# A change to a kernel

A Trainium2 kernel in raw Bass. Each change is traced through the code before it is run; then its result is given, and at the end why.

## The inputs

From the reference program:

~~~python
kernel_name = 'mk_xattn_ffn_d1_seqx_r8_8e9638'
~~~

The reference program's inputs, by name, type and shape:

~~~text
x: float32 [128, 64, 128]
ctx_1024: float32 [128, 64, 128]
L0_xattn_Wq: float32 [128, 128]
L0_xattn_Wk: float32 [128, 128]
L0_xattn_Wv: float32 [128, 128]
L0_ffn_router_w: float32 [128, 8]
L0_ffn_up_w: float32 [8, 128, 512]
L0_ffn_down_w: float32 [8, 512, 128]
~~~

## The kernel

This version passes the check below. Parts that the changes do not touch are left out, as marked.

~~~python
from contextlib import ExitStack
import concourse.bass as bass
from concourse import mybir
F32 = mybir.dt.float32
F32R = mybir.dt.float32r
ALU = mybir.AluOpType
ACT = mybir.ActivationFunctionType
AX = mybir.AxisListType
P = 128
HEADS = 16
TOPK = 4
EPS = 1e-5
E_BASE = 2.718281828459045
def build(nc, x, ctx_in, wq, wk, wv, router_w, up_w, down_w, out):
    NSEQ, SEQ, D = x.shape
    _, _, HID = up_w.shape
    E = router_w.shape[1]
    DH = D // HEADS
    NORM = float(DH) ** -0.5
    PAIR = 2 * SEQ
    TOK = 512
    PAIRS = TOK // PAIR
    G = NSEQ * SEQ // TOK
    S = 2
    J = HEADS // S
    PARTS = 4
    T = HEADS // 2
    CH = HID // P
# ... lines 29 to 41 stand in the diff
    x_v = x.rearrange("(g r b) s d -> g (b s) r d", r=PAIRS, b=2)
    c_v = ctx_in.rearrange("(g r b) s d -> g (b s) r d", r=PAIRS, b=2)
    o_v = out.rearrange("(g r b) s d -> g (b s) r d", r=PAIRS, b=2)
    with ExitStack() as stack:
        def sb(name, shape, dt=F32):
            return stack.enter_context(nc.sbuf_tensor(name, shape, dt))
        def ps(name, shape):
            return stack.enter_context(nc.psum_tensor(name, shape, F32))
        def sem(name):
            return stack.enter_context(nc.semaphore(name))
        up_hi = sb("up_hi", [P, E, HID], F32R)
        up_lo = sb("up_lo", [P, E, HID], F32R)
        dn_hi = sb("dn_hi", [P, E, CH, D], F32R)
        dn_lo = sb("dn_lo", [P, E, CH, D], F32R)
        w_hi = sb("w_hi", [P, 3, D], F32R)
        w_lo = sb("w_lo", [P, 3, D], F32R)
# ... lines 58 to 61 left out
        pick = sb("pick", [P, E, P], F32R)
# ... lines 63 to 65 left out
        x_in = sb("x_in", [P, 2, PAIRS, D])
# ... lines 67 to 72 left out
        cT_hi = sb("cT_hi", [P, TOK], F32R)
        cT_lo = sb("cT_lo", [P, TOK], F32R)
        xT_hi = sb("xT_hi", [P, TOK], F32R)
        xT_lo = sb("xT_lo", [P, TOK], F32R)
        q_hi = sb("q_hi", [P, 2, SEQ, PAIRS], F32R)
        q_lo = sb("q_lo", [P, 2, SEQ, PAIRS], F32R)
        k_hi = sb("k_hi", [P, 2, PAIRS, SEQ], F32R)
        k_lo = sb("k_lo", [P, 2, PAIRS, SEQ], F32R)
        v_sb = sb("v_sb", [P, PAIRS, 2, DH * T])
        q_rows = sb("q_rows", [P, J, 2 * SEQ, PAIRS], F32R)
        k_rows = sb("k_rows", [P, J, S, PAIRS, SEQ], F32R)
        v_rows = sb("v_rows", [P, PAIRS, 2, 2, (DH + 1) * T])
        row_max = sb("row_max", [P, HEADS])
# ... lines 86 to 92 stand in the diff
        wT = sb("wT", [P, TOK], F32R)
        logit_max = sb("logit_max", [P, PAIRS])
        logits = sb("logits", [P, PAIRS, E])
        expert_p = sb("expert_p", [P, PAIRS, E])
        above = sb("above", [P, PAIRS, E, E])
        same = sb("same", [P, PAIRS, E, E])
        rank = sb("rank", [P, PAIRS, E])
# ... lines 100 to 105 left out
        h_full = sb("h_full", [P, NH, TOK])
        w_raw = h_full[:].rearrange("p a m -> p (a m)")[:, 0:3 * D].rearrange("p (i d) -> p i d", i=3)
        h_hi = sb("h_hi", [P, NH, TOK], F32R)
        h_lo = sb("h_lo", [P, NH, TOK], F32R)
        wb = sb("wb", [P, TOK])
        prod = sb("prod", [P, 2, TOK])
# ... lines 112 to 114 left out
        p_t = ps("p_t", [P, 512])
        p_m = ps("p_m", [P, 512])
        p_u = ps("p_u", [P, 2, 512])
        p_y = ps("p_y", [P, 2, 512])
        up_loaded = sem("up_loaded")
        dn_loaded = sem("dn_loaded")
        w_loaded = sem("w_loaded")
        x_loaded = sem("x_loaded")
        c_loaded = sem("c_loaded")
        q_placed = sem("q_placed")
        k_placed = sem("k_placed")
        v_placed = sem("v_placed")
# ... lines 127 to 134 stand in the diff
        w_split_done = sem("w_split_done")
        pick_ready = sem("pick_ready")
        var_ready = [sem(f"var_ready_{k}") for k in (1, 2)]
        rstd_ready = [sem(f"rstd_ready_{k}") for k in (1, 2)]
        ln_step = [sem(f"ln_step_{k}") for k in (1, 2)]
        xn_ready = [sem(f"xn_ready_{k}") for k in (1, 2)]
        c_turned = sem("c_turned")
        x_turned = sem("x_turned")
        cT_hi_ready = sem("cT_hi_ready")
        cT_lo_ready = sem("cT_lo_ready")
        xT_hi_ready = sem("xT_hi_ready")
        xT_lo_ready = sem("xT_lo_ready")
        k_made = sem("k_made")
        v_made = sem("v_made")
        q_made = sem("q_made")
        k_hi_ready = sem("k_hi_ready")
        k_lo_ready = sem("k_lo_ready")
        v_ready = sem("v_ready")
        q_hi_ready = sem("q_hi_ready")
        q_lo_ready = sem("q_lo_ready")
# ... lines 155 to 162 left out
        o_read = sem("o_read")
        x1_ready = sem("x1_ready")
# ... lines 165 to 172 left out
        rank_in = sem("rank_in")
        weights_ready = sem("weights_ready")
        wT_turned = sem("wT_turned")
        round_done = sem("round_done")
        compared = sem("compared")
        wT_ready = sem("wT_ready")
        wb_made = sem("wb_made")
# ... lines 180 to 188 stand in the diff
        acc_ready = sem("acc_ready")
        out_turned = sem("out_turned")
        out_ready = sem("out_ready")
        block = stack.enter_context(nc.Block())
        def f32(ap):
# ... lines 194 to 208 stand in the diff
            with eng.Fori(0, (G - 4) // 2) as i:
                step(2 * i + 1, 1, True, True, True)
                step(2 * i + 2, 0, True, True, True)
            step(G - 3, 1, True, True, True)
# ... lines 213 to 225 stand in the diff
        def _(sp):
            for i, w in enumerate((wk, wv, wq)):
                sp.dma_start(w_raw[:, i, :], w).then_inc(w_loaded, 16)
            sp.dma_start(r_raw[:], router_w).then_inc(w_loaded, 16)
            def spread(rows_of, placed):
                for s in range(S):
                    for b in range(2):
                        for part in range(PARTS):
                            row = 2 * PARTS * DH * s + PARTS * DH * b + DH * part
                            to, src = rows_of(s, b, part, slice(row, row + DH))
                            sp.dma_start(f32(to), f32(src[64 * s:64 * s + 64, b, :, :])).then_inc(placed, 16)
            def load_x_c(g, odd):
                if begun(g):
                    sp.wait_ge(c_turned, g)
                sp.dma_start(c_in[:], c_v[g]).then_inc(c_loaded, 16)
                if begun(g, 2):
                    sp.wait_ge(x1_ready, PAIRS * (g - 1))
                sp.dma_start(x_in[:, odd], x_v[g]).then_inc(x_loaded, 16)
# ... lines 244 to 255 stand in the diff
                if slot == Q_OUT + 1:
                    sp.wait_ge(q_hi_ready, g + 1)
# ... lines 258 to 275 stand in the diff
                sp.wait_ge(out_ready, g + 1)
                sp.dma_start(o_v[g], o_sb[:]).then_inc(stored, 16)
            def experts(g, odd, slot):
                if slot == OUT + 1 and begun(g):
                    store(g - 1)
            def drain(g):
                store(g - 1)
                sp.wait_ge(stored, 16 * G)
# ... lines 284 to 290 stand in the diff
            nc.gpsimd.memset(minus_half[:], -0.5)
            nc.gpsimd.memset(e_base[:], E_BASE).then_inc(pool_const, 1)
            pool.wait_ge(pool_const, 4)
            nc.gpsimd.affine_select(out=ident[:], in_=ident[:], compare_op=ALU.not_equal, fill=1.0, base=0,
                                    pattern=[[-1, P]], channel_multiplier=1).then_inc(pool_const, 1)
            nc.gpsimd.affine_select(out=earlier[:], in_=earlier[:], compare_op=ALU.is_gt, fill=0.0, base=0,
                                    pattern=[[1, E], [-1, E]], channel_multiplier=0).then_inc(pool_const, 1)
            nc.gpsimd.affine_select(out=sel, in_=sel, compare_op=ALU.not_equal, fill=1.0, base=0,
                                    pattern=[[-1, E], [0, P]], channel_multiplier=1).then_inc(pool_const, 1)
            pool.wait_ge(pool_const, 7)
            nc.gpsimd.affine_select(out=sel, in_=sel, compare_op=ALU.not_equal, fill=1.0, base=-E,
                                    pattern=[[-1, E], [0, P]], channel_multiplier=1).then_inc(pool_const, 1)
            def inv_root(g, k):
                pool.wait_ge(var_ready[k], g + 1)
                nc.gpsimd.tensor_tensor(rstd[:], var_eps[:], minus_half[:], ALU.pow).then_inc(rstd_ready[k], 1)
# ... lines 306 to 312 stand in the diff
                    r = POWERS.index(slot)
                    pool.wait_ge(logits_read, g + 1)
                    nc.gpsimd.tensor_tensor(expert_p[:, r, :], e_base[:], logits[:, r, :], ALU.pow).then_inc(powers, 1)
                if slot == ROUTE + 3:
                    pool.wait_ge(compared, g + 1)
                    nc.gpsimd.tensor_tensor(same[:], same[:], earlier[:].unsqueeze(1).broadcast_to([P, PAIRS, E, E]),
                                            ALU.mult).then_inc(ties_marked, 1)
                    pool.wait_ge(ties_marked, g + 1)
                    nc.gpsimd.tensor_tensor(above[:], above[:], same[:], ALU.add).then_inc(rank_in, 1)
            def add(g, odd, e):
                pool.wait_ge(prod_ready, E * g + e + 1)
                if e >= 2:
                    pool.wait_ge(acc_ready, (E - 1) * g + e - 1)
                nc.gpsimd.tensor_tensor(acc[:], acc[:], prod[:, e % 2, :], ALU.add).then_inc(acc_ready, 1)
            def experts(g, odd, slot):
                if slot in (0, CH) and begun(g):
                    add(g - 1, 1 - odd, E - 2 + slot // CH)
# ... lines 330 to 339 stand in the diff
                add(g - 1, 1, E - 2)
                add(g - 1, 1, E - 1)
            by_group(pool, front, back, experts, drain)
        @block.scalar
        def _(act):
            def front(g, odd, slot):
                if slot == TURN_C:
                    act.wait_ge(c_turned, g + 1)
                    nc.scalar.copy(cT_hi[:], p_t[:]).then_inc(cT_hi_ready, 1)
# ... lines 349 to 371 stand in the diff
                        act.wait_ge(shifted, PAIRS * g + r + 1)
                        nc.scalar.activation(probs[:, r, :, :], probs[:, r, :, :], ACT.Exp, scale=NORM).then_inc(exp_done, 1)
                if EXP + 3 <= slot < EXP + 1 + PAIRS:
                    r = slot - EXP - 1
                    act.wait_ge(turned, PAIRS * g + r + 1)
                    act.wait_ge(av_done, PAIRS * g + r)
                    nc.scalar.copy(probsT[:].rearrange("p t m -> p (t m)"),
                                   p_s[:].rearrange("p s m -> p (s m)")).then_inc(pT_ready, 1)
                if slot == TURN_X2:
                    act.wait_ge(x2_turned, g + 1)
                    nc.scalar.copy(x2_hi[:, odd, :], p_t[:]).then_inc(x2_hi_ready, 1)
            def spread_weight(g, e):
                act.wait_ge(wb_made, E * g + e + 1)
                if e or begun(g):
                    act.wait_ge(prod_ready, E * g + e)
                nc.scalar.copy(wb[:], p_y[:, (e + 1) % 2, :]).then_inc(wb_ready, 1)
            def experts(g, odd, slot):
                if slot % CH == 2:
                    if slot > CH:
                        spread_weight(g, slot // CH - 1)
                    elif begun(g):
                        spread_weight(g - 1, E - 1)
                if slot == W_TURN + 1:
                    act.wait_ge(wT_turned, g + 1)
                    nc.scalar.copy(wT[0:2 * E, :], p_m[0:2 * E, :]).then_inc(wT_ready, 1)
                act.wait_ge(up_done, U * g + slot + 1)
# ... lines 398 to 423 stand in the diff
                w = w.rearrange("p (t h d) -> p h d t", h=2, d=DH) if i == 1 else w.rearrange("p (j s d) -> p s d j", s=S, d=DH)
                to = lambda t: t[:, i, :].rearrange("p (a b c) -> p a b c", a=2, b=DH)
                nc.vector.tensor_copy(to(w_hi), w).then_inc(w_step, 1)
                dve.wait_ge(w_step, i + 1)
                nc.vector.tensor_tensor(to(w_lo), w, f32(to(w_hi)), ALU.subtract).then_inc(w_split_done, 1)
            nc.vector.tensor_copy(r_hi[:], r_raw[:]).then_inc(w_step, 1)
# ... lines 430 to 443 stand in the diff
                i.then_inc(ln_step[k], 1)
                dve.wait_ge(ln_step[k], 2 * g + 1)
                nc.vector.memset(var_eps[:], 0.0)
                for r in range(PAIRS):
                    i = nc.vector.bn_aggr(mean_var[:, r, :], stats[:, r, :])
                i.then_inc(ln_step[k], 1)
                dve.wait_ge(ln_step[k], 2 * g + 2)
                nc.vector.tensor_scalar(var_eps[:], mean_var[:, :, 1], EPS, None, ALU.add).then_inc(var_ready[k], 1)
            def normalise(g, k, src):
                dve.wait_ge(rstd_ready[k], g + 1)
                for r in range(PAIRS):
                    i = nc.vector.tensor_scalar(xn[:, r, :], src[:, r, :], mean_var[:, r, 0:1], rstd[:, r:r + 1],
                                                ALU.subtract, ALU.mult)
                i.then_inc(xn_ready[k], 1)
            def front(g, odd, slot):
                if slot == NORM1:
                    dve.wait_ge(x_loaded, 16 * (g + 1))
                    moments(g, 0, x_in[:, odd])
                if slot == NORM1 + 3:
                    if begun(g, 2):
                        dve.wait_ge(x2_turned, g - 1)
                    normalise(g, 0, x_in[:, odd])
                if slot == TURN_C:
                    dve.wait_ge(cT_hi_ready, g + 1)
                    nc.vector.tensor_tensor(cT_lo[:], p_t[:], f32(cT_hi[:]), ALU.subtract).then_inc(cT_lo_ready, 1)
# ... lines 469 to 475 stand in the diff
                            out=k_lo[:, b, :, :], in0=p_t[:].rearrange("p (r b k) -> p b r k", b=2, k=SEQ)[:, b, :, :],
# ... lines 477 to 488 stand in the diff
                    r = slot // SCORE_EVERY
                    sc = p_s[:].rearrange("p s (j k) -> p (s j) k", k=SEQ)
                    if slot % SCORE_EVERY == 0:
                        dve.wait_ge(scores_ready, PAIRS * g + r + 1)
                        nc.vector.tensor_reduce(row_max[:], sc, AX.X, ALU.max).then_inc(max_ready, 1)
                    else:
                        dve.wait_ge(max_ready, PAIRS * g + r + 1)
                        nc.vector.tensor_tensor(probs[:, r, :, :], sc, row_max[:].unsqueeze(2).broadcast_to([P, HEADS, SEQ]),
                                                ALU.subtract).then_inc(shifted, 1)
                if slot == EXP:
                    for r in range(2):
                        dve.wait_ge(turned, PAIRS * g + r + 1)
                        if r or begun(g):
                            dve.wait_ge(av_done, PAIRS * g + r)
                        nc.vector.tensor_copy(probsT[:].rearrange("p t m -> p (t m)"),
                                              p_s[:].rearrange("p s m -> p (s m)")).then_inc(pT_ready, 1)
                if slot == EXP or EXP + 2 < slot < EXP + 2 + PAIRS:
                    r = max(slot - EXP - 2, 0)
                    dve.wait_ge(av_done, PAIRS * g + r + 1)
                    o = p_m[:, 0:T * 4 * (DH + 1)].rearrange("p (t b h d) -> p b t h d", t=T, b=2, h=2)
                    inv = inv_sum[:].rearrange("p (t h) -> p t h", h=2)
                    for b in range(2):
                        rows = slice(64 * b, 64 * b + 64)
# ... lines 512 to 525 stand in the diff
                if slot == NORM2 + 1:
                    dve.wait_ge(x_turned, g + 1 + beside)
                    normalise(g, 1, x1[:, odd])
                if slot == TURN_X2:
                    dve.wait_ge(x2_hi_ready, g + 1)
                    nc.vector.tensor_tensor(x2_lo[:, odd, :], p_t[:], f32(x2_hi[:, odd, :]), ALU.subtract).then_inc(x2_lo_ready, 1)
                if slot == ROUTE + 1:
                    dve.wait_ge(logits_ready, g + 1)
                    lg = p_m[:, 0:PAIRS * E].rearrange("p (r e) -> p r e", e=E)
                    nc.vector.tensor_reduce(logit_max[:], lg, AX.X, ALU.max).then_inc(route_step, 1)
                    dve.wait_ge(route_step, 6 * g + 1)
                    nc.vector.tensor_tensor(logits[:], lg, logit_max[:].unsqueeze(2).broadcast_to([P, PAIRS, E]),
                                            ALU.subtract).then_inc(logits_read, 1)
                if slot == ROUTE + 2:
# ... lines 540 to 544 left out
                if slot == ROUTE + 5:
                    dve.wait_ge(rank_in, g + 1)
                    nc.vector.tensor_reduce(rank[:], above[:], AX.X, ALU.add).then_inc(route_step, 1)
                if slot == ROUTE + 7:
                    dve.wait_ge(powers, PAIRS * (g + 1))
                    dve.wait_ge(route_step, 6 * g + 2)
                    nc.vector.scalar_tensor_tensor(out=w_sel[:].rearrange("p r e -> p (r e)"), in0=rank[:].rearrange("p r e -> p (r e)"),
                                                   scalar=TOPK - 0.5, in1=expert_p[:].rearrange("p r e -> p (r e)"),
# ... lines 553 to 559 stand in the diff
                    nc.vector.tensor_tensor(w_norm[:], w_sel[:], w_inv[:].unsqueeze(2).broadcast_to([P, PAIRS, E]),
                                            ALU.mult).then_inc(route_step, 1)
                    dve.wait_ge(route_step, 6 * g + 6)
                    nc.vector.tensor_copy(w_round[:], w_norm[:]).then_inc(round_done, 1)
                    dve.wait_ge(round_done, g + 1)
                    nc.vector.tensor_copy(w_split[:, :, 0, :], f32(w_round[:]))
                    nc.vector.tensor_tensor(w_split[:, :, 1, :], w_norm[:], f32(w_round[:]), ALU.subtract).then_inc(weights_ready, 1)
            def weigh(g, odd, e):
                dve.wait_ge(down_done, U * g + CH * (e + 1))
# ... lines 569 to 571 left out
                elif e in (1, 2) and begun(g):
                    dve.wait_ge(acc_ready, (E - 1) * g)
                to = acc[:] if e == 0 else prod[:, e % 2, :]
                nc.vector.tensor_tensor(to, p_y[:, e % 2, :], wb[:], ALU.mult).then_inc(prod_ready, 1)
            def residual(g, odd):
                dve.wait_ge(out_turned, g + 1)
                if begun(g):
                    dve.wait_ge(stored, 16 * g)
                nc.vector.tensor_tensor(o_sb[:].rearrange("p r d -> p (r d)"), p_t[:],
                                        x1[:, odd].rearrange("p r d -> p (r d)"), ALU.add).then_inc(out_ready, 1)
            def experts(g, odd, slot):
                first = not begun(g)
                if slot % CH == 3:
                    if slot > CH:
                        weigh(g, odd, slot // CH - 1)
# ... lines 587 to 603 stand in the diff
                weigh(g - 1, 1, E - 1)
                residual(g - 1, 1)
            by_group(dve, front, back, experts, drain)
        @block.tensor
        def _(pe):
            pe.wait_ge(w_loaded, 64)
            pe.wait_ge(pool_const, 5)
            for i in range(3):
                mm = nc.tensor.transpose(p_m[:, i * D:(i + 1) * D], w_raw[:, i, :], ident[:])
            mm.then_inc(w_turned, 1)
            pe.wait_ge(w_split_done, 4)
            def three(out, lhs_hi, lhs_lo, rhs_hi, rhs_lo, start=True, stop=True):
                nc.tensor.matmul(out, lhs_hi, rhs_hi, start=start, stop=False)
                nc.tensor.matmul(out, lhs_hi, rhs_lo, start=False, stop=False)
                return nc.tensor.matmul(out, lhs_lo, rhs_hi, start=False, stop=stop)
            def turn(bank, src):
                for r in range(4):
                    mm = nc.tensor.transpose(bank[:, r * P:(r + 1) * P], src[:, r, :], ident[:])
                return mm
            def front(g, odd, slot):
                if slot == TURN_C:
                    pe.wait_ge(c_loaded, 16 * (g + 1))
                    if begun(g, 2):
                        pe.wait_ge(x2_hi_ready, g - 1)
                        pe.wait_ge(x2_lo_ready, g - 1)
# ... lines 629 to 654 stand in the diff
                    if r == 0:
                        if begun(g):
                            pe.wait_ge(pT_ready, PAIRS * g)
                        pe.wait_ge(k_placed, 16 * 2 * S * PARTS * (g + 1))
                        pe.wait_ge(q_placed, 16 * 2 * S * PARTS * (g + 1))
                    else:
                        pe.wait_ge(shifted, PAIRS * g + r)
                    for j in range(J):
                        mm = nc.tensor.matmul(p_s[:, j // 4, j % 4 * S * SEQ:(j % 4 + 1) * S * SEQ], q_rows[:, j, :, r],
                                              k_rows[:, j, :, r, :], start=True, stop=True)
                    mm.then_inc(scores_ready, 1)
                if EXP + 2 <= slot < EXP + 2 + PAIRS:
                    r = slot - EXP - 2
# ... lines 668 to 675 stand in the diff
                    w = 4 * (DH + 1)
                    for t in range(T):
                        mm = nc.tensor.matmul(p_m[:, t * w:(t + 1) * w], probsT[:, t, :], vr[:, :, :, t], start=True, stop=True)
                    mm.then_inc(av_done, 1)
                if EXP + 1 <= slot < EXP + 1 + PAIRS:
                    r = slot - EXP - 1
                    if r == 0:
                        pe.wait_ge(shifted, PAIRS * (g + 1))
                    pe.wait_ge(exp_done, PAIRS * g + r + 1)
                    for t in range(T):
                        mm = nc.tensor.transpose(p_s[:, t // 4, t % 4 * P:(t % 4 + 1) * P],
                                                 probs[:, r, 2 * t:2 * t + 2, :].rearrange("p h k -> p (h k)"), ident[:])
                    mm.then_inc(turned, 1)
# ... lines 689 to 696 stand in the diff
                    pe.wait_ge(x2_lo_ready, g + 1)
                    pe.wait_ge(o_read, PAIRS * (g + 1))
                    for r in range(PAIRS):
                        tok = slice(r * P, (r + 1) * P)
                        mm = three(p_m[:, r * E:(r + 1) * E], x2_hi[:, odd, tok], x2_lo[:, odd, tok], r_hi[:], r_lo[:])
# ... lines 702 to 711 stand in the diff
                three(p_y[:, e % 2, :], dn_hi[:, e, c, :], dn_lo[:, e, c, :], h_hi[:, unit % NH, :], h_lo[:, unit % NH, :],
                      start=(c == 0), stop=(c == CH - 1)).then_inc(down_done, 1)
            def turn_out(g, odd):
                pe.wait_ge(acc_ready, (E - 1) * (g + 1))
                turn(p_t, acc[:].rearrange("p (r m) -> p r m", r=PAIRS)).then_inc(out_turned, 1)
            def spread_weight(g, odd, e):
                if e == 0:
                    pe.wait_ge(wT_ready, g + 1)
                if e or begun(g):
                    pe.wait_ge(prod_ready, E * g + e)
                nc.tensor.matmul(p_y[:, (e + 1) % 2, :], pick[:, e, :], wT[:], start=True, stop=True).then_inc(wb_made, 1)
            def experts(g, odd, slot):
                first = not begun(g)
                e, c = slot // CH, slot % CH
                if slot == 0:
# ... lines 727 to 738 stand in the diff
                    down(g, slot - LAG)
                elif not first:
                    down(g - 1, U + slot - LAG)
                if c == 1:
                    if e:
                        spread_weight(g, odd, e - 1)
                    elif not first:
                        spread_weight(g - 1, 1 - odd, E - 1)
                if slot == W_TURN:
                    pe.wait_ge(weights_ready, g + 1)
                    for r in range(PAIRS):
                        mm = nc.tensor.transpose(p_m[0:2 * E, r * P:(r + 1) * P],
                                                 w_split[:, r, :, :].rearrange("p a e -> p (a e)"), ident[:])
                    mm.then_inc(wT_turned, 1)
                if slot == OUT and not first:
                    turn_out(g - 1, 1 - odd)
            def drain(g):
                for unit in range(U - LAG, U):
                    down(g - 1, unit)
                    if unit == U - 2:
                        spread_weight(g - 1, 1, E - 1)
                turn_out(g - 1, 1)
            by_group(pe, front, back, experts, drain)
_INS = ['x', 'ctx_1024', 'L0_xattn_Wq', 'L0_xattn_Wk', 'L0_xattn_Wv', 'L0_ffn_router_w', 'L0_ffn_up_w', 'L0_ffn_down_w']
_OUTS = [((128, 64, 128), 'float32')]
def kernel(**inputs):
# ... lines 765 to 774 left out
    for i, (shape, dtype) in enumerate(_OUTS):
# ... lines 776 to 780 left out
~~~

## The check

Each version is built for the chip and then run in the instruction-level simulator with its race detector on. The run must end, and the outputs must be finite and agree with the reference within bounds. A version can fail by a data race, a semaphore race, a deadlock, NaN or inf, wrong values, a read of memory that it has not written, or a refusal by the build. The simulator fills memory that was never written with NaN and refuses most reads of bytes that still belong to an earlier tile.

## Change 1, to the kernel above

~~~diff
--- before.py
+++ after.py
@@ -29,13 +29,15 @@
     U = E * CH
     HALF = PAIRS * SEQ
     LAG = 3
-    TURN_C, NORM1, V_OUT, TURN_X, K_OUT, Q_OUT, V_MOVE = 1, 2, 3, 8, 10, 12, 18
+    TURN_C, NORM1, TURN_X, K_OUT, Q_OUT, V_OUT, V_MOVE = 1, 2, 8, 10, 12, 14, 18
     SCORE_EVERY = 3
     EXP = SCORE_EVERY * PAIRS
-    NORM2, TURN_X2, ROUTE = 18, 21, 23
-    POWERS = (25, 26, 27, 29)
+    NORM2, TURN_X2, ROUTE = 18, 22, 24
+    POWERS = (26, 27, 29, 30)
     W_TURN, OUT = 2, 6
     NH = 4
+    ACT_HI = [slot for slot in range(0, U, 2) if slot != EXP]
+    DVE_HI = [slot for slot in range(U) if slot not in ACT_HI]
     POOL_LOW = [slot for slot in range(U) if (slot % 2 and slot not in POWERS) or slot in (6, 10)]
     DVE_LOW = [slot for slot in range(U) if slot not in POOL_LOW]
     assert PAIR == P and D == P and S * 2 * PARTS * DH == P and G % 2 == 0
@@ -86,7 +88,7 @@
         probs = sb("probs", [P, PAIRS, HEADS, SEQ])
         probsT = sb("probsT", [P, T, P])
         inv_sum = sb("inv_sum", [P, HEADS])
-        att = sb("att", [P, HEADS, DH])
+        att = sb("att", [P, 2, HEADS, DH])
         x1 = sb("x1", [P, 2, PAIRS, D])
         x2_hi = sb("x2_hi", [P, 2, TOK], F32R)
         x2_lo = sb("x2_lo", [P, 2, TOK], F32R)
@@ -127,8 +129,9 @@
         stored = sem("stored")
         pool_const = sem("pool_const")
         zeroed = sem("zeroed")
+        k_zeroed = sem("k_zeroed")
+        v_zeroed = sem("v_zeroed")
         w_turned = sem("w_turned")
-        const_step = sem("const_step")
         w_step = sem("w_step")
         up_split = sem("up_split")
         dn_split = sem("dn_split")
@@ -180,9 +183,9 @@
         wb_ready = sem("wb_ready")
         up_done = sem("up_done")
         h_full_ready = sem("h_full_ready")
-        h_hi_ready = sem("h_hi_ready")
+        h_hi_act = sem("h_hi_act")
         h_hi_dve = sem("h_hi_dve")
-        h_lo_ready = sem("h_lo_ready")
+        h_lo_dve = sem("h_lo_dve")
         h_lo_pool = sem("h_lo_pool")
         down_done = sem("down_done")
         prod_ready = sem("prod_ready")
@@ -194,15 +197,20 @@
             return ap.bitcast(F32)
         def raw_weights():
             return probs[:].rearrange("p r h k -> p (r h k)")
+        def raw_pick():
+            return h_full[:, 2:4, :].rearrange("p a m -> p (a m)")
+        def raw_down():
+            return (probsT[:].rearrange("p t m -> p (t m)"), v_rows[:].rearrange("p r b h c -> p (r b h c)")[:, 0:2 * HID],
+                    x1[:].rearrange("p a r d -> p (a r d)"), prod[:].rearrange("p a m -> p (a m)"))
         def by_group(eng, front, back, experts, drain):
             def step(g, odd, with_experts, with_back, with_front):
                 for slot in range(U):
                     if with_experts:
                         experts(g, odd, slot)
+                    if with_front:
+                        front(g + 2, odd, slot)
                     if with_back:
                         back(g + 1, 1 - odd, slot, with_front)
-                    if with_front:
-                        front(g + 2, odd, slot)
             step(-2, 0, False, False, True)
             step(-1, 1, False, True, True)
             step(0, 0, True, True, True)
@@ -213,13 +221,22 @@
             step(G - 2, 0, True, True, False)
             step(G - 1, 1, True, False, False)
             drain(G)
+        def high_done(eng, g, slot):
+            if slot < 0:
+                g, slot = g - 1, slot + U
+            if slot in ACT_HI:
+                eng.wait_ge(h_hi_act, len(ACT_HI) * g + ACT_HI.index(slot) + 1)
+            else:
+                eng.wait_ge(h_hi_dve, len(DVE_HI) * g + DVE_HI.index(slot) + 1)
         def low_done(eng, g, slot):
             if slot < 0:
                 g, slot = g - 1, slot + U
             if slot in POOL_LOW:
                 eng.wait_ge(h_lo_pool, len(POOL_LOW) * g + POOL_LOW.index(slot) + 1)
             else:
-                eng.wait_ge(h_lo_ready, len(DVE_LOW) * g + DVE_LOW.index(slot) + 1)
+                eng.wait_ge(h_lo_dve, len(DVE_LOW) * g + DVE_LOW.index(slot) + 1)
+        def k_out(g):
+            return K_OUT if begun(g) else TURN_C + 1
         def begun(g, n=1):
             return not isinstance(g, int) or g >= n
         @block.sync
@@ -244,12 +261,14 @@
             def front(g, odd, slot):
                 if slot == 0 and not begun(g):
                     load_x_c(0, 0)
-                    sp.wait_ge(pick_ready, 1)
                     sp.dma_start(raw_weights().rearrange("p (e h) -> p e h", e=E),
                                  up_w.rearrange("e d h -> d e h")).then_inc(up_loaded, 16)
-                if slot == K_OUT + 1:
+                    for i, raw in enumerate(raw_down()):
+                        sp.dma_start(raw.rearrange("p (e c d) -> p e c d", e=2, c=CH),
+                                     down_w[2 * i:2 * i + 2].rearrange("e (c p) d -> p e c d", p=P)).then_inc(dn_loaded, 16)
+                if slot == k_out(g) + 1:
                     if not begun(g):
-                        sp.wait_ge(zeroed, 4)
+                        sp.wait_ge(k_zeroed, 1)
                     sp.wait_ge(k_hi_ready, g + 1)
                     sp.wait_ge(k_lo_ready, g + 1)
                     spread(lambda s, b, part, rows: (k_rows[rows, :, s, :, :], (k_hi, k_lo)[part % 2]), k_placed)
@@ -258,18 +277,17 @@
                     sp.wait_ge(q_lo_ready, g + 1)
                     spread(lambda s, b, part, rows: (q_rows[rows, :, SEQ * b:SEQ * b + SEQ, :], (q_hi, q_lo)[part // 2]), q_placed)
                 if slot == V_MOVE:
+                    if not begun(g):
+                        sp.wait_ge(v_zeroed, 1 + 2 * PAIRS)
                     if begun(g):
                         sp.wait_ge(av_done, PAIRS * g)
+                    sp.wait_ge(v_ready, g + 1)
                     for hp in range(2):
                         for b in range(2):
                             sp.dma_start(v_rows[64 * hp:64 * hp + 64, :, b, hp, 0:DH * T],
                                          v_sb[64 * b:64 * b + 64, :, hp, :]).then_inc(v_placed, 16)
                     if not (isinstance(g, int) and g == G - 1):
                         load_x_c(g + 1, 1 - odd)
-                    if not begun(g):
-                        sp.wait_ge(up_split, 2)
-                        sp.dma_start(raw_weights().rearrange("p (e c d) -> p e c d", e=E, c=CH),
-                                     down_w.rearrange("e (c p) d -> p e c d", p=P)).then_inc(dn_loaded, 16)
             def back(g, odd, slot, beside):
                 pass
             def store(g):
@@ -284,7 +302,7 @@
             by_group(sp, front, back, experts, drain)
         @block.gpsimd
         def _(pool):
-            sel = probs[:, 0, :, :].rearrange("p h k -> p (h k)").rearrange("p (e m) -> p e m", e=E)
+            sel = raw_pick().rearrange("p (e m) -> p e m", e=E)
             nc.gpsimd.memset(ident[:], 0.0).then_inc(pool_const, 1)
             nc.gpsimd.memset(earlier[:], 1.0).then_inc(pool_const, 1)
             nc.gpsimd.memset(sel, 0.0).then_inc(pool_const, 1)
@@ -306,7 +324,14 @@
             def front(g, odd, slot):
                 if slot == NORM1:
                     inv_root(g, 0)
+                    if not begun(g):
+                        nc.gpsimd.memset(f32(k_rows[:]), 0.0).then_inc(k_zeroed, 1)
             def back(g, odd, slot, beside):
+                if slot == EXP + 1 or EXP + 2 < slot < EXP + 2 + PAIRS:
+                    r = max(slot - EXP - 2, 0)
+                    pool.wait_ge(o_read, PAIRS * g + r + 1)
+                    nc.gpsimd.tensor_tensor(x1[:, odd, r, :], x_in[:, odd, r, :], att[:, r % 2].rearrange("p h d -> p (h d)"),
+                                            ALU.add).then_inc(x1_ready, 1)
                 if slot == NORM2:
                     inv_root(g, 1)
                 if slot in POWERS:
@@ -330,10 +355,7 @@
                 if slot % CH == 0 and slot // CH >= 3:
                     add(g, odd, slot // CH - 2)
                 if slot in POOL_LOW:
-                    if slot % 2:
-                        pool.wait_ge(h_hi_dve, U // 2 * g + slot // 2 + 1)
-                    else:
-                        pool.wait_ge(h_hi_ready, U // 2 * g + slot // 2 + 1)
+                    high_done(pool, g, slot)
                     nc.gpsimd.tensor_tensor(h_lo[:, slot % NH, :], h_full[:, slot % NH, :], f32(h_hi[:, slot % NH, :]),
                                             ALU.subtract).then_inc(h_lo_pool, 1)
             def drain(g):
@@ -349,23 +371,17 @@
                 if slot == TURN_X:
                     act.wait_ge(x_turned, g + 1)
                     nc.scalar.copy(xT_hi[:], p_t[:]).then_inc(xT_hi_ready, 1)
-                if slot == V_OUT:
-                    if begun(g):
-                        act.wait_ge(v_placed, 16 * 4 * g)
-                    act.wait_ge(v_made, g + 1)
-                    nc.scalar.activation(v_sb[:].rearrange("p r h c -> p (r h c)"), p_m[:], ACT.Relu).then_inc(v_ready, 1)
-                if slot == K_OUT:
+                if slot == k_out(g):
                     if begun(g):
                         act.wait_ge(k_placed, 16 * 2 * S * PARTS * g)
                     act.wait_ge(k_made, g + 1)
                     nc.scalar.activation(k_hi[:], p_t[:].rearrange("p (r b k) -> p b r k", b=2, k=SEQ),
                                          ACT.Relu).then_inc(k_hi_ready, 1)
-                if slot == Q_OUT:
+                if slot == V_OUT:
                     if begun(g):
-                        act.wait_ge(q_placed, 16 * 2 * S * PARTS * g)
-                    act.wait_ge(q_made, g + 1)
-                    nc.scalar.activation(q_hi[:], p_t[:].rearrange("p (r b k) -> p b k r", b=2, k=SEQ),
-                                         ACT.Relu).then_inc(q_hi_ready, 1)
+                        act.wait_ge(v_placed, 16 * 4 * g)
+                    act.wait_ge(v_made, g + 1)
+                    nc.scalar.activation(v_sb[:].rearrange("p r h c -> p (r h c)"), p_t[:], ACT.Relu).then_inc(v_ready, 1)
             def back(g, odd, slot, beside):
                 if slot == EXP:
                     for r in range(PAIRS):
@@ -398,26 +414,16 @@
                 if slot >= NH or begun(g):
                     low_done(act, g, slot - NH)
                 nc.scalar.activation(h_full[:, slot % NH, :], p_u[:, slot % 2, :], ACT.Gelu_apprx_tanh).then_inc(h_full_ready, 1)
-                if slot % 2 == 0:
+                if slot in ACT_HI:
                     if slot >= NH or begun(g):
                         act.wait_ge(down_done, U * g + slot - NH + 1)
-                    nc.scalar.activation(h_hi[:, slot % NH, :], p_u[:, slot % 2, :], ACT.Gelu_apprx_tanh).then_inc(h_hi_ready, 1)
+                    nc.scalar.activation(h_hi[:, slot % NH, :], p_u[:, slot % 2, :], ACT.Gelu_apprx_tanh).then_inc(h_hi_act, 1)
             def drain(g):
                 spread_weight(g - 1, E - 1)
             by_group(act, front, back, experts, drain)
         @block.vector
         def _(dve):
             nc.vector.memset(f32(q_rows[:]), 0.0).then_inc(zeroed, 1)
-            nc.vector.memset(v_rows[:], 0.0).then_inc(zeroed, 1)
-            nc.vector.memset(f32(wT[:]), 0.0).then_inc(zeroed, 1)
-            nc.vector.memset(f32(k_rows[:]), 0.0).then_inc(zeroed, 1)
-            dve.wait_ge(zeroed, 4)
-            for hp in range(2):
-                for r in range(PAIRS):
-                    nc.vector.memset(v_rows[64 * hp:64 * hp + 64, r, :, hp, DH * T:], 1.0).then_inc(const_step, 1)
-            dve.wait_ge(pool_const, 8)
-            nc.vector.tensor_copy(pick[:].rearrange("p e m -> p (e m)"),
-                                  probs[:, 0, :, :].rearrange("p h k -> p (h k)")).then_inc(pick_ready, 1)
             dve.wait_ge(w_turned, 1)
             for i in range(3):
                 w = p_m[:, i * D:(i + 1) * D]
@@ -430,14 +436,29 @@
             dve.wait_ge(w_step, 4)
             nc.vector.tensor_tensor(r_lo[:], r_raw[:], f32(r_hi[:]), ALU.subtract).then_inc(w_split_done, 1)
             def split_weights():
-                raw = raw_weights()
-                for loaded, hi, lo, done in ((up_loaded, up_hi[:].rearrange("p e h -> p (e h)"), up_lo[:].rearrange("p e h -> p (e h)"), up_split),
-                                             (dn_loaded, dn_hi[:].rearrange("p e c d -> p (e c d)"), dn_lo[:].rearrange("p e c d -> p (e c d)"), dn_split)):
-                    dve.wait_ge(loaded, 16)
-                    nc.vector.tensor_copy(hi, raw).then_inc(done, 1)
-                    dve.wait_ge(done, 1)
-                    nc.vector.tensor_tensor(lo, raw, f32(hi), ALU.subtract).then_inc(done, 1)
-                dve.wait_ge(dn_split, 2)
+                dve.wait_ge(up_loaded, 16)
+                dve.wait_ge(dn_loaded, 64)
+                hi, lo = (w[:].rearrange("p e h -> p (e h)") for w in (up_hi, up_lo))
+                nc.vector.tensor_copy(hi, raw_weights()).then_inc(up_split, 1)
+                dve.wait_ge(up_split, 1)
+                nc.vector.tensor_tensor(lo, raw_weights(), f32(hi), ALU.subtract).then_inc(up_split, 1)
+                for i, raw in enumerate(raw_down()):
+                    hi, lo = (w[:, 2 * i:2 * i + 2].rearrange("p e c d -> p (e c d)") for w in (dn_hi, dn_lo))
+                    nc.vector.tensor_copy(hi, raw).then_inc(dn_split, 1)
+                    dve.wait_ge(dn_split, 2 * i + 1)
+                    nc.vector.tensor_tensor(lo, raw, f32(hi), ALU.subtract).then_inc(dn_split, 1)
+                dve.wait_ge(up_split, 2)
+                dve.wait_ge(dn_split, 8)
+                nc.vector.memset(v_rows[:], 0.0).then_inc(v_zeroed, 1)
+                dve.wait_ge(v_zeroed, 1)
+                for hp in range(2):
+                    for r in range(PAIRS):
+                        nc.vector.memset(v_rows[64 * hp:64 * hp + 64, r, :, hp, DH * T:], 1.0).then_inc(v_zeroed, 1)
+                nc.vector.memset(f32(wT[:]), 0.0).then_inc(zeroed, 1)
+                dve.wait_ge(pool_const, 8)
+                nc.vector.tensor_copy(pick[:].rearrange("p e m -> p (e m)"), raw_pick()).then_inc(pick_ready, 1)
+                dve.wait_ge(pick_ready, 1)
+                dve.wait_ge(zeroed, 2)
             def moments(g, k, src):
                 for r in range(PAIRS):
                     i = nc.vector.bn_stats(stats[:, r, :], src[:, r, :])
@@ -469,7 +490,7 @@
                 if slot == TURN_X:
                     dve.wait_ge(xT_hi_ready, g + 1)
                     nc.vector.tensor_tensor(xT_lo[:], p_t[:], f32(xT_hi[:]), ALU.subtract).then_inc(xT_lo_ready, 1)
-                if slot == K_OUT:
+                if slot == k_out(g):
                     dve.wait_ge(k_hi_ready, g + 1)
                     for b in range(2):
                         i = nc.vector.scalar_tensor_tensor(
@@ -477,12 +498,17 @@
                             scalar=0.0, in1=f32(k_hi[:, b, :, :]), op0=ALU.max, op1=ALU.subtract)
                     i.then_inc(k_lo_ready, 1)
                 if slot == Q_OUT:
+                    if begun(g):
+                        dve.wait_ge(q_placed, 16 * 2 * S * PARTS * g)
+                    dve.wait_ge(q_made, g + 1)
+                    nc.vector.tensor_scalar(q_hi[:].rearrange("p b k r -> p (b k) r"), p_t[:].rearrange("p (r m) -> p m r", r=PAIRS),
+                                            0.0, None, ALU.max).then_inc(q_hi_ready, 1)
                     dve.wait_ge(q_hi_ready, g + 1)
                     nc.vector.scalar_tensor_tensor(
                         out=q_lo[:].rearrange("p b k r -> p (b k) r"), in0=p_t[:].rearrange("p (r m) -> p m r", r=PAIRS),
                         scalar=0.0, in1=f32(q_hi[:]).rearrange("p b k r -> p (b k) r"), op0=ALU.max,
                         op1=ALU.subtract).then_inc(q_lo_ready, 1)
-                if slot == U - 1 and not begun(g):
+                if slot == V_MOVE and not begun(g):
                     split_weights()
             def back(g, odd, slot, beside):
                 if slot < EXP and slot % SCORE_EVERY < 2:
@@ -512,14 +538,13 @@
                         i = nc.vector.reciprocal(inv[rows], o[rows, b, :, :, DH])
                     i.then_inc(sums_ready, 1)
                     dve.wait_ge(sums_ready, PAIRS * g + r + 1)
+                    if r >= 2:
+                        dve.wait_ge(x1_ready, PAIRS * g + r - 1)
                     for b in range(2):
                         rows = slice(64 * b, 64 * b + 64)
-                        i = nc.vector.tensor_tensor(att[rows].rearrange("p (t h) d -> p t h d", h=2), o[rows, b, :, :, 0:DH],
+                        i = nc.vector.tensor_tensor(att[rows, r % 2].rearrange("p (t h) d -> p t h d", h=2), o[rows, b, :, :, 0:DH],
                                                     inv[rows].unsqueeze(3).broadcast_to([64, T, 2, DH]), ALU.mult)
                     i.then_inc(o_read, 1)
-                    dve.wait_ge(o_read, PAIRS * g + r + 1)
-                    nc.vector.tensor_tensor(x1[:, odd, r, :], x_in[:, odd, r, :], att[:].rearrange("p h d -> p (h d)"),
-                                            ALU.add).then_inc(x1_ready, 1)
                 if slot == NORM2:
                     dve.wait_ge(x1_ready, PAIRS * (g + 1))
                     moments(g, 1, x1[:, odd])
@@ -553,7 +578,6 @@
                                                    op0=ALU.is_lt, op1=ALU.mult).then_inc(route_step, 1)
                     dve.wait_ge(route_step, 6 * g + 3)
                     nc.vector.tensor_reduce(w_sum[:], w_sel[:], AX.X, ALU.add).then_inc(route_step, 1)
-                if slot == ROUTE + 8:
                     dve.wait_ge(route_step, 6 * g + 4)
                     nc.vector.reciprocal(w_inv[:], w_sum[:]).then_inc(route_step, 1)
                     dve.wait_ge(route_step, 6 * g + 5)
@@ -587,17 +611,14 @@
                     elif not first:
                         weigh(g - 1, 1 - odd, E - 1)
                 dve.wait_ge(h_full_ready, U * g + slot + 1)
-                if slot % 2:
+                if slot in DVE_HI:
                     if slot >= NH or not first:
                         dve.wait_ge(down_done, U * g + slot - NH + 1)
                     nc.vector.tensor_copy(h_hi[:, slot % NH, :], h_full[:, slot % NH, :]).then_inc(h_hi_dve, 1)
                 if slot in DVE_LOW:
-                    if slot % 2:
-                        dve.wait_ge(h_hi_dve, U // 2 * g + slot // 2 + 1)
-                    else:
-                        dve.wait_ge(h_hi_ready, U // 2 * g + slot // 2 + 1)
+                    high_done(dve, g, slot)
                     nc.vector.tensor_tensor(h_lo[:, slot % NH, :], h_full[:, slot % NH, :], f32(h_hi[:, slot % NH, :]),
-                                            ALU.subtract).then_inc(h_lo_ready, 1)
+                                            ALU.subtract).then_inc(h_lo_dve, 1)
                 if slot == OUT and not first:
                     residual(g - 1, 1 - odd)
             def drain(g):
@@ -629,26 +650,35 @@
                     turn(p_t, c_in).then_inc(c_turned, 1)
                 if slot == TURN_X:
                     pe.wait_ge(xn_ready[0], g + 1)
+                    if begun(g):
+                        pe.wait_ge(cT_hi_ready, g + 1)
+                        pe.wait_ge(cT_lo_ready, g + 1)
+                    else:
+                        pe.wait_ge(k_hi_ready, 1)
+                        pe.wait_ge(k_lo_ready, 1)
                     if begun(g, 3):
                         pe.wait_ge(out_ready, g - 2)
                     turn(p_t, xn).then_inc(x_turned, 1)
-                if slot == V_OUT:
+                if slot == k_out(g):
+                    if begun(g):
+                        pe.wait_ge(xT_hi_ready, g + 1)
+                        pe.wait_ge(xT_lo_ready, g + 1)
                     pe.wait_ge(cT_hi_ready, g + 1)
                     pe.wait_ge(cT_lo_ready, g + 1)
-                    if begun(g, 2):
-                        pe.wait_ge(wT_ready, g - 1)
-                    for r in range(PAIRS):
-                        tok = slice(r * P, (r + 1) * P)
-                        mm = three(p_m[:, tok], cT_hi[:, tok], cT_lo[:, tok], w_hi[:, 1, :], w_lo[:, 1, :])
-                    mm.then_inc(v_made, 1)
-                if slot == K_OUT:
-                    pe.wait_ge(xT_hi_ready, g + 1)
-                    pe.wait_ge(xT_lo_ready, g + 1)
                     three(p_t[:], w_hi[:, 0, :], w_lo[:, 0, :], cT_hi[:], cT_lo[:]).then_inc(k_made, 1)
                 if slot == Q_OUT:
                     pe.wait_ge(k_hi_ready, g + 1)
                     pe.wait_ge(k_lo_ready, g + 1)
+                    pe.wait_ge(xT_hi_ready, g + 1)
+                    pe.wait_ge(xT_lo_ready, g + 1)
                     three(p_t[:], w_hi[:, 2, :], w_lo[:, 2, :], xT_hi[:], xT_lo[:]).then_inc(q_made, 1)
+                if slot == V_OUT:
+                    pe.wait_ge(q_hi_ready, g + 1)
+                    pe.wait_ge(q_lo_ready, g + 1)
+                    for r in range(PAIRS):
+                        tok = slice(r * P, (r + 1) * P)
+                        mm = three(p_t[:, tok], cT_hi[:, tok], cT_lo[:, tok], w_hi[:, 1, :], w_lo[:, 1, :])
+                    mm.then_inc(v_made, 1)
             def back(g, odd, slot, beside):
                 if slot < EXP and slot % SCORE_EVERY == 0:
                     r = slot // SCORE_EVERY
@@ -668,8 +698,6 @@
                     pe.wait_ge(pT_ready, PAIRS * g + r + 1)
                     if r == 0:
                         pe.wait_ge(v_placed, 16 * 4 * (g + 1))
-                        if beside:
-                            pe.wait_ge(v_ready, g + 2)
                     else:
                         pe.wait_ge(o_read, PAIRS * g + r)
                     vr = v_rows[:, r, :, :, :].rearrange("p b h (d t) -> p (b h) d t", t=T)
@@ -689,8 +717,7 @@
                 if slot == TURN_X2:
                     pe.wait_ge(xn_ready[1], g + 1)
                     if beside:
-                        pe.wait_ge(q_hi_ready, g + 2)
-                        pe.wait_ge(q_lo_ready, g + 2)
+                        pe.wait_ge(v_ready, g + 2)
                     turn(p_t, xn).then_inc(x2_turned, 1)
                 if slot == ROUTE:
                     pe.wait_ge(x2_hi_ready, g + 1)
@@ -702,10 +729,7 @@
                     mm.then_inc(logits_ready, 1)
             def down(g, unit):
                 e, c = unit // CH, unit % CH
-                if unit % 2:
-                    pe.wait_ge(h_hi_dve, U // 2 * g + unit // 2 + 1)
-                else:
-                    pe.wait_ge(h_hi_ready, U // 2 * g + unit // 2 + 1)
+                high_done(pe, g, unit)
                 low_done(pe, g, unit)
                 if c == 0 and (e or begun(g)):
                     pe.wait_ge(wb_ready, E * g + e)
@@ -727,12 +751,12 @@
                     pe.wait_ge(x2_lo_ready, g + 1)
                     pe.wait_ge(x2_hi_ready, g + 1)
                     if first:
-                        pe.wait_ge(dn_split, 2)
+                        pe.wait_ge(dn_split, 8)
                 if slot >= 2 or not first:
-                    if slot % 2:
+                    if (slot - 2) % U in ACT_HI:
+                        high_done(pe, g, slot - 2)
+                    else:
                         pe.wait_ge(h_full_ready, U * g + slot - 1)
-                    else:
-                        pe.wait_ge(h_hi_ready, U // 2 * g + slot // 2)
                 hid = slice(c * P, (c + 1) * P)
                 three(p_u[:, slot % 2, :], up_hi[:, e, hid], up_lo[:, e, hid], x2_hi[:, odd, :], x2_lo[:, odd, :]).then_inc(up_done, 1)
                 if slot >= LAG:
~~~

### Trace

1. Hunks in order.
 - Constants: V_OUT 3→14, NORM2 chain shifted (TURN_X2 22, ROUTE 24), POWERS (26,27,29,30), new ACT_HI/DVE_HI.
 - `att` gains a dimension of 2. Semaphores: k_zeroed and v_zeroed come, const_step goes, h_hi/h_lo names change.
 - `raw_pick` lies in h_full[2:4]; `raw_down` lies in probsT, v_rows, x1 and prod. `by_group` runs front before back.
 - `high_done`, `low_done` and `k_out` helpers.
 - SP: four dn loads at slot 0; k_zeroed, v_zeroed and v_ready waits.
 - Pool: sel moves; k_rows memset; x1 add.
 - ACT: V reads p_t, and the Q step goes.
 - DVE: the `v_rows` and `wT` start-up memsets move into split_weights, now at slot 18; q_hi is made here; att is doubled; the ROUTE+8 work moves to ROUTE+7.
 - PE: V goes to p_t, K order and waits change, AV loses its v_ready wait, and the hi counters change.

2. Sizes. probs is 4·16·64 = 4096 = E·HID, so E=8, HID=512, CH=4, U=32, DH=8, T=8, EXP=12, G=16. Each raw_down part needs 2·4·128 = 1024 floats: probsT 8·128, v_rows 1152 cut to `0:2 * HID`, x1 2·4·128, prod 2·512. All fit. raw_pick is h_full floats 1024–2047, while w_raw is 0–383, so they are disjoint. att grows by 512 bytes per partition, which is small.

3. Does start-up scratch collide with real use? SP loads at slot 0 of front(0). DVE's split_weights runs at slot 18 after `dve.wait_ge(dn_loaded, 64)`, which is all four DMAs, and `up_loaded` 16. It waits `dn_split` 8 before the v_rows memset, then `v_zeroed` 1, then makes 8 ones memsets, total 9. SP waits `1 + 2 * PAIRS` = 9 before moving V. x1, probsT and prod are rewritten only in steps that depend on later DVE work. ACT's first h_full write needs up_done, which PE issues only after x2_lo_ready from DVE, later than the pick copy. Scratch is closed.

4. q_rows: the old `sp.wait_ge(zeroed, 4)` also covered q_rows. The Q spread now waits only for q_hi_ready and q_lo_ready. Both are incremented by DVE instructions queued after the q_rows memset, and the Trainium skill gives VectorE a strict FIFO queue, so increments of later instructions follow the memset. k_rows is zeroed by Pool; SP waits `k_zeroed` 1 before spreading, and PE reaches it through k_placed.

5. p_t, g=0: slot 1 turn, slot 2 K (waits cT hi/lo), slot 8 TURN_X (waits k_hi, k_lo), slot 12 Q (waits xT hi/lo), slot 14 V (waits q_hi, q_lo). For g=1, TURN_C has no x2 wait; may it overwrite V of g=0 under ACT's read? It waits `c_loaded` 32. SP issues that load at V_MOVE behind `sp.wait_ge(v_ready, g + 1)`, which closes it. For g≥2 the x2 waits g-1 cover back(g-2), itself after `v_ready, g + 2`.

6. turn_out at slot 6 writes p_t after TURN_C at slot 1. The old V_OUT at slot 3 held PE for cT_hi_ready and cT_lo_ready; that has moved. Is a read of p_t still open? Before turn_out at slot 6, PE waits `high_done(pe, g, 4)`, an ACT increment issued after ACT's slot 1 copy on its FIFO queue. turn_out also waits acc_ready (E-1)·g (for group g-1), whose last add follows prod_ready from DVE's weigh at slot 3, after DVE's slot 1 cT_lo. Both readers are finished. TURN_X at slot 8 then waits `out_ready, g - 2`, matching residual(g-3). In step G-2 there is no front; TURN_X2 waits xn_ready[1] from DVE slot 19, after residual at slot 6.

7. p_m: V no longer uses it, so AV's dropped v_ready protects nothing there. AV r=0 at slot 14 follows PE's `wT_ready` wait at slot 5 of the same step, so ACT's wT copy is done. Later AVs wait o_read, and logits wait o_read 4(g+1).

8. Deadlock around slots 12–17. DVE slot 12 back blocks for av_done, which PE issues at slot 14. PE slot 14 front needs q_lo, made in DVE slot 12 front, now before back. PE slot 14 experts uses h_full_ready for slot 12, since 12 is in DVE_HI, and down(11), with DVE's high at slot 11 and Pool's low at slot 11. So AV r=0 is reached; it needs pT_ready from DVE slot 12. DVE's r=1 copy then needs turned r=1 and av_done r=0, both PE slot 14. PE slot 15 down(12) needs DVE's hi and lo of slot 12, issued in experts before that back. Pool's x1 at slot 13 needs o_read r=0 from DVE slot 12. ACT slots 15 and 16 need turned r=2, 3, from PE slots 15 and 16. No cycle appears.

9. x1 on Pool: DVE writes att[r % 2], o_read releases Pool, and r=2 waits x1_ready 4g+1, which is r=0's add. Across groups, moments waits for all four. residual reads x1[1-odd] at slot 6, before DVE's o_read at slot 12, so Pool cannot overwrite early. x_in reload waits PAIRS·(g-1), now Pool's count, covering the reader two groups back. All operands are SBUF, so GpSimd's lack of PSUM access is respected.

10. k_rows and q_rows overwrites: front(g) K at slot 10 follows scores of back(g-1) at slots 0, 3, 6, 9 on PE's in-order matmuls. SP spreads only after k_hi and k_lo. v_rows waits av_done 4g, and AV ends at slot 17, before V_MOVE 18.

11. High/low counters: ACT_HI has 15 entries, DVE_HI 17. Slot 0 of a later group calls high_done with -2, which becomes group g-1, slot 30, in ACT_HI; slot 1 uses h_full_ready U·g, group g-1's slot 31. h_hi writers wait down_done for slot-NH, and down waits low_done, so every reader has finished. h_full is reused only after low_done.

12. Routing: DVE 25 reads logits, Pool powers at 26, 27, 29, 30, compare at 26 and ties at 27, rank at DVE 29, and slot 31 waits powers 4(g+1). route_step still runs 1 to 6 in order, with each self-wait present. weights_ready at slot 31 precedes W_TURN slot 2.

13. q_hi on DVE: tensor_scalar with max 0 from PSUM into SBUF, one PSUM input, shapes [P, 128, 4] on both sides; q_placed guards reuse, and q_lo waits q_hi_ready.

14. Weighing: no fault stands. The riskiest access is turn_out's p_t write at slot 6 after V_OUT's move, closed by the slot-4 `high_done` wait and the prod_ready→acc_ready chain. What remains is omitted lines and dependence on FIFO completion. The forecast is a pass.

Verdict before the run: it passes the check (chance of passing: 85 in 100).

### Result

The version passed the check.

## Why change 1 passed

A near version deadlocked:

~~~text
DeadlockException: Deadlock detected!
simulate(): machine quiescent with 35 timeline(s) still parked — deadlock:
  core 0 I-1085: parked on SemWait { wait: SyncWait { sync_type: semaphore, id: 161, ant_name: Some("wT_turned"), wait_mode: sem_ge_imm, wait_value: Some(1), wait_reg: None }, receive_overhead_ns: 8 }
  core 0 I-156: parked on SemWait { wait: SyncWait { sync_type: semaphore, id: 136, ant_name: Some("k_hi_ready"), wait_mode: sem_ge_imm, wait_value: Some(3), wait_reg: None }, receive_overhead_ns: 0 }
[cut]
~~~

From that version to this one:

~~~diff
--- before.py
+++ after.py
@@ -579,5 +579,4 @@
                     dve.wait_ge(route_step, 6 * g + 3)
                     nc.vector.tensor_reduce(w_sum[:], w_sel[:], AX.X, ALU.add).then_inc(route_step, 1)
-                if slot == ROUTE + 8:
                     dve.wait_ge(route_step, 6 * g + 4)
                     nc.vector.reciprocal(w_inv[:], w_sum[:]).then_inc(route_step, 1)
~~~

The tightest place is the end of routing. The change moves `ROUTE` from 23 to 24, and `by_group` runs `for slot in range(U)` with U = 8 · 4 = 32, so the last slot is 31. `if slot == ROUTE + 8` meant 31 before the change; with `ROUTE` at 24 it means 32, which no pass of the loop reaches. The version that passed has no such test: reciprocal, normalising, rounding and splitting follow `w_sum` under `if slot == ROUTE + 7`, slot 31.

The near version keeps that test, the only differing line. Its DVE never issues the block ending in `.then_inc(weights_ready, 1)`. PE then stays at `pe.wait_ge(weights_ready, g + 1)` in slot `W_TURN` = 2 of the first step with experts, so `wT_turned` is not incremented. The message shows a wait for `wT_turned` at 1, which is ACT's `act.wait_ge(wT_turned, g + 1)` with g = 0. The wait for `k_hi_ready` at 3 belongs to group 2, whose K matmul comes at slot 10 of that same step, behind the stuck PE; the waiter is likely SP, since the message names no engine. The deciding rule comes from the code: a slot test at or above U is dead.

The trace in hindsight. Step 12 decided the case: it placed the last routing work at slot 31, followed `route_step` through 1 to 6, and put `weights_ready` before `W_TURN`. It did not work out that `ROUTE + 8` would now be 32, which is what the near version exposes.

Step 12's compare at slot 26 rests on lines left out. Step 4 takes VectorE's FIFO, with SP's waits on increments of later DVE instructions, as proof that the `q_rows` memset has finished. The result settles, for the simulator only, the doubts over `p_t` reuse in steps 5 and 6 and the cycle in step 8.

To carry over. When a change shifts a slot constant in a schedule tested by equality inside `range(U)`, recompute every offset built on it, and check that the largest stays at or below U − 1 and that the semaphore it increments still comes before its wait.
